# A change to a kernel

A Trainium2 kernel in Tile for eight cores. Each change is traced through the code before it is run; then its result is given, and at the end why.

## The inputs

From the reference program:

~~~python
kernel_name = 'mk_xattn_ffn_d1_seqx_r4_a83ddf'
~~~

The reference program's inputs, by name, type and shape, before any split over the cores:

~~~text
x: bfloat16 [8, 256, 256]
ctx_1024: bfloat16 [8, 120, 256]
L0_xattn_Wq: bfloat16 [256, 512]
L0_xattn_Wkv: bfloat16 [256, 1024]
L0_xattn_null_kv: bfloat16 [2, 64]
L0_xattn_ln_q_g: bfloat16 [512]
L0_xattn_ln_q_b: bfloat16 [512]
L0_xattn_ln_out_g: bfloat16 [512]
L0_xattn_ln_out_b: bfloat16 [512]
L0_xattn_Wout: bfloat16 [512, 256]
L0_ffn_norm_weight: bfloat16 [256]
L0_ffn_router_w: bfloat16 [8, 256]
L0_ffn_router_b: bfloat16 [8]
L0_ffn_fc1_w: bfloat16 [8, 1024, 256]
L0_ffn_fc1_b: bfloat16 [8, 1024]
L0_ffn_fc2_w: bfloat16 [8, 256, 1024]
L0_ffn_fc2_b: bfloat16 [8, 256]
~~~

## The kernel

This version passes the check below.

~~~python
from concourse import mybir
import concourse.bass as bass
A = mybir.AluOpType
F = mybir.ActivationFunctionType
AX = mybir.AxisListType
BF = mybir.dt.bfloat16
F32 = mybir.dt.float32
I32 = mybir.dt.int32
EPS = 1e-5
MESH = ("core_a", "core_b", "hbm")
GROUPS = [list(range(8))]
NIT = 6
def input_shard_spec():
    return {
        "x": (MESH, None, None),
        "ctx_1024": (MESH, None, None),
        "L0_ffn_fc1_w": (MESH, None, None),
        "L0_ffn_fc1_b": (MESH, None),
        "L0_ffn_fc2_w": (MESH, None, None),
        "L0_ffn_fc2_b": (MESH, None),
    }
def kernel(tc, ins, outs):
    nc = tc.nc
    with tc.sbuf_pool(name="sb", bufs=1) as sb, tc.psum_pool(name="pp", bufs=1) as pp, nc.allow_low_precision("exact small counts"):
        sh = {
            "pe": sb.tile([128, 256], F32, name="pe"),
            "pea": sb.tile([128, 8, 2], F32, name="pea"),
            "xa": sb.tile([128, 8, 512], BF, name="xa"),
            "slr": sb.tile([128, 8, 2], F32, name="slr"),
            "ya0": sb.tile([128, 8, 256], BF, name="ya0"),
            "ya1": sb.tile([128, 8, 256], BF, name="ya1"),
            **{f"fa{t}{q}": sb.tile([128, 8, 256], BF, name=f"fa{t}{q}") for t in range(2) for q in range(2)},
        }
        with tc.manual_schedule():
            with tc.collective(replica_groups=GROUPS, shared_outs=[t[:] for t in sh.values()], sems=len(sh)) as cc:
                build(tc, nc, sb, pp, ins, outs, sh, cc, dict(zip(sh, cc.sems)))
def build(tc, nc, sb, pp, ins, outs, sh, cc, sems):
    PE, V, S, G, D = nc.tensor, nc.vector, nc.scalar, nc.gpsimd, nc.sync
    x, ctx = ins["x"][0], ins["ctx_1024"][0]
    wq, wkv, nkv = ins["L0_xattn_Wq"], ins["L0_xattn_Wkv"], ins["L0_xattn_null_kv"]
    wout = ins["L0_xattn_Wout"]
    def sbt(name, shape, dt=BF):
        return sb.tile(shape, dt, name=name)
    def ps(bank, name, shape, dt=F32):
        return pp.tile(shape, dt, name=name, tag=f"bank{bank}")
    def mm(out, lhsT, rhs, start=True, stop=True):
        PE.matmul(out, lhsT, rhs, start=start, stop=stop)
    wqs = sbt("wqs", [128, 2, 512])
    S.dma_start(out=wqs[:], in_=wq[:, :].rearrange("(k p) f -> p k f", p=128))
    rowg = sbt("rowg", [4, 128])
    S.dma_start(out=rowg[:], in_=ins["L0_xattn_ln_out_g"][:].rearrange("(k p) -> k p", p=128))
    S.preload_act_table_set("natural_log_exp_and_others")
    xt = sbt("xt", [128, 2, 256])
    D.dma_start(out=xt[:], in_=x.rearrange("(t p) f -> p t f", p=128))
    cx = sbt("cx", [120, 256])
    D.dma_start(out=cx[:], in_=ctx)
    gqr = sbt("gqr", [128, 512])
    D.dma_start(out=gqr[:], in_=ins["L0_xattn_ln_q_g"][:].unsqueeze(0).to_broadcast([128, 512]))
    wo = sbt("wo", [128, 4, 256])
    D.dma_start(out=wo[:], in_=wout[:, :].rearrange("(k p) f -> p k f", p=128))
    wks = sbt("wks", [128, 2, 512])
    wvs = sbt("wvs", [128, 2, 512])
    D.dma_start(out=wks[:], in_=wkv[:, 0:512].rearrange("(k p) f -> p k f", p=128))
    nkr = sbt("nkr", [1, 2, 64])
    D.dma_start(out=nkr[:], in_=nkv[0:1, :].unsqueeze(1).to_broadcast([1, 2, 64]))
    bqr = sbt("bqr", [128, 512])
    D.dma_start(out=bqr[:], in_=ins["L0_xattn_ln_q_b"][:].unsqueeze(0).to_broadcast([128, 512]))
    D.dma_start(out=wvs[:], in_=wkv[:, 512:1024].rearrange("(k p) f -> p k f", p=128))
    vs = sbt("vs", [121, 8, 64])
    D.dma_start(out=vs[120:121, :, :], in_=nkv[1:2, :].unsqueeze(1).to_broadcast([1, 8, 64]))
    rbr = sbt("rbr", [128, 8])
    D.dma_start(out=rbr[:], in_=ins["L0_ffn_router_b"][:].unsqueeze(0).to_broadcast([128, 8]))
    f1 = sbt("f1", [128, 8, 256])
    D.dma_start(out=f1[:], in_=ins["L0_ffn_fc1_w"][0].rearrange("(k p) h -> p k h", p=128))
    f2 = sbt("f2", [128, 2, 1024])
    D.dma_start(out=f2[:], in_=ins["L0_ffn_fc2_w"][0].rearrange("(k p) f -> p k f", p=128))
    b1row = sbt("b1row", [4, 2, 128])
    D.dma_start(out=b1row[:], in_=ins["L0_ffn_fc1_b"][0].rearrange("(i a p) -> a i p", a=4, p=128))
    b2r = sbt("b2r", [128, 256])
    D.dma_start(out=b2r[:], in_=ins["L0_ffn_fc2_b"][:, :].to_broadcast([128, 256]))
    zb = sbt("zb", [128, 512])
    V.memset(zb[:], 0.0)
    def warm(k, n=256, bank=7):
        dm = ps(bank, "dm", [128, 512])
        for _ in range(k):
            mm(dm[:, 0:n], zb[:, 0:128], zb[:, 0:n])
    pi = sbt("pi", [128, 1], I32)
    G.iota(pi[:], pattern=[[0, 1]], base=0, channel_multiplier=1)
    jrow = sbt("jrow", [128, 16], F32)
    G.iota(jrow[:], pattern=[[1, 16]], base=0, channel_multiplier=0, allow_small_or_imprecise_dtypes=True)
    ones = sbt("ones", [128, 256])
    G.memset(ones[:], 1.0)
    ident = sbt("ident", [128, 128])
    G.affine_select(out=ident[:], in_=ones[:, 0:128], pattern=[[-1, 128]], compare_op=A.is_equal, fill=0.0, base=0, channel_multiplier=1)
    rows = sbt("rows", [8, 256])
    G.dma_start(out=rows[0:4, 0:128], in_=ins["L0_xattn_ln_out_b"][:].rearrange("(k p) -> k p", p=128))
    G.dma_start(out=rows[0:2, 128:256], in_=ins["L0_ffn_norm_weight"][:].rearrange("(k p) -> k p", p=128))
    rws = sbt("rws", [8, 256])
    G.dma_start(out=rws[:], in_=ins["L0_ffn_router_w"][:, :])
    epsc = sbt("epsc", [128, 2], F32)
    G.memset(epsc[:, 0:1], EPS)
    G.memset(epsc[:, 1:2], EPS * EPS)
    blk = sbt("blk", [128, 2])
    G.memset(blk[:], 0.0)
    G.memset(blk[0:64, 0:1], 0.125)
    G.memset(blk[64:128, 1:2], 0.125)
    onesf = sbt("onesf", [128, 128], F32)
    G.memset(onesf[:], 1.0)
    ctxbd = sbt("ctxbd", [128, 4, 128])
    G.memset(ctxbd[:], 0.0)
    ind = sbt("ind", [8, 4, 128])
    G.tensor_copy(ind[:].rearrange("h j (a d) -> h (j a) d", a=2), ident[0:8, 0:8].unsqueeze(2).to_broadcast([8, 8, 64]))
    ind4 = sbt("ind4", [4, 4, 128])
    pji = sbt("pji", [128, 1], I32)
    V.tensor_scalar(pji[:], pi[:], 15, None, A.bitwise_and)
    pf = sbt("pf", [128, 1], F32)
    V.tensor_copy(pf[:], pi[:])
    pj = sbt("pj", [128, 1], F32)
    V.tensor_copy(pj[:], pji[:])
    cid = sbt("cid", [128, 2], F32)
    V.tensor_scalar(cid[:, 0:1], pf[:], 1.0, None, A.add)
    V.tensor_scalar(cid[:, 1:2], pf[:], 129.0, None, A.add)
    mask16 = sbt("mask16", [128, 16])
    V.tensor_scalar(mask16[:], jrow[:], pj[:], None, A.is_equal)
    cst = sbt("cst", [128, NIT], F32)
    for i in range(NIT):
        st = 16.0 ** -(i + 1)
        sn = st / 16 if i + 1 < NIT else 0.0
        V.tensor_scalar(cst[:, i:i + 1], pj[:], sn - st, -st, A.mult, A.add)
    bas = sbt("bas", [128, NIT + 1], F32)
    V.tensor_scalar(bas[:, 0:1], pj[:], 1.0 / 16, None, A.mult)
    mc = sbt("mc", [128, NIT + 1], F32)
    V.memset(mc[:, 0:1], 0.0)
    warm(5, 512, 0)
    mvx = sbt("mvx", [128, 2, 2], F32)
    xc = [sbt(f"xc{t}", [128, 256]) for t in range(2)]
    st6 = [sbt(f"stx{t}", [128, 6], F32) for t in range(2)]
    for t in range(2):
        V.bn_stats(st6[t][:], xt[:, t, :])
    for t in range(2):
        V.bn_aggr(mvx[:, t, :], st6[t][:])
    for t in range(2):
        V.tensor_scalar(xc[t][:], xt[:, t, :], mvx[:, t, 0:1], None, A.subtract)
    wm = sbt("wm", [128, 2], F32)
    junk = sbt("junk", [128, 512])
    for k in range(2):
        S.activation(junk[:], wqs[:, k, :], F.Copy, scale=1.0 / 512, accum_out=wm[:, k:k + 1])
    pxT = ps(1, "pxT", [128, 2, 256], BF)
    for t in range(2):
        for h in range(2):
            PE.transpose(pxT[:, h, t * 128:(t + 1) * 128], xt[:, t, h * 128:(h + 1) * 128], ident[:])
    warm(1, 512, 0)
    prow = ps(2, "prow", [128, 32], BF)
    PE.transpose(prow[:, 0:4], rowg[:], ident[0:4, 0:4])
    pxc = ps(3, "pxc", [128, 2, 256], BF)
    for t in range(2):
        for h in range(2):
            PE.transpose(pxc[:, h, t * 128:(t + 1) * 128], xc[t][:, h * 128:(h + 1) * 128], ident[:])
    pcx = ps(4, "pcx", [128, 2, 120], BF)
    for k in range(2):
        PE.transpose(pcx[:, k, :], cx[:, k * 128:(k + 1) * 128], ident[0:120, 0:120])
    woT = sbt("woT", [128, 2, 512])
    def wo_t(bank, h):
        p = ps(bank, f"pwo{h}", [128, 512], BF)
        for j in range(4):
            PE.transpose(p[:, j * 128:(j + 1) * 128], wo[:, j, h * 128:(h + 1) * 128], ident[:])
        return p
    pwo0 = wo_t(5, 0)
    cxT = sbt("cxT", [128, 2, 120])
    xcT = [sbt(f"xcT{t}", [128, 2, 128]) for t in range(2)]
    xT = sbt("xT", [128, 2, 256])
    cols = sbt("cols", [128, 10], F32)
    wc = [sbt(f"wc{k}", [128, 512]) for k in range(2)]
    wcg = [sbt(f"wcg{k}", [128, 512]) for k in range(2)]
    epsq = sbt("epsq", [128, 2], F32)
    V.tensor_scalar(wc[0][:], wqs[:, 0, :], wm[:, 0:1], None, A.subtract)
    V.tensor_copy(xcT[0][:], pxc[:, :, 0:128])
    S.copy(xcT[1][:], pxc[:, :, 128:256])
    S.copy(cols[:, 0:4], prow[:, 0:4])
    V.tensor_scalar(wc[1][:], wqs[:, 1, :], wm[:, 1:2], None, A.subtract)
    V.tensor_copy(cxT[:], pcx[:])
    V.tensor_scalar(epsq[:], mvx[:, :, 1], EPS, EPS, A.add, A.mult)
    for k in range(2):
        V.tensor_tensor(wcg[k][:], wc[k][:], gqr[:], A.mult)
    q0 = [ps(6 + t, f"q0{t}", [128, 512]) for t in range(2)]
    for t in range(2):
        for k in range(2):
            mm(q0[t][:], xcT[t][:, k, :], wc[k][:], k == 0, k == 1)
    pwo1 = wo_t(3, 1)
    V.tensor_copy(woT[:, 0, :], pwo0[:])
    V.tensor_copy(woT[:, 1, :], pwo1[:])
    V.tensor_copy(xT[:], pxT[:])
    pk = ps(4, "pk", [128, 4, 128])
    nkf = nkr[:].rearrange("p a d -> p (a d)")
    for j in range(4):
        for k in range(2):
            mm(pk[:, j, 0:120], wks[:, k, j * 128:(j + 1) * 128], cxT[:, k, :], k == 0, k == 1)
    for j in range(4):
        mm(pk[:, j, 120:121], nkf, ones[0:1, 0:1])
    q1 = [ps((5, 0)[t], f"q1{t}", [128, 512]) for t in range(2)]
    for t in range(2):
        for k in range(2):
            mm(q1[t][:], xcT[t][:, k, :], wcg[k][:], k == 0, k == 1)
    gn = sbt("gn", [128, 8])
    dg = sbt("dg", [128, 4, 128])
    G.tensor_scalar(gn[:, 0:4], cols[:, 0:4], -1.0 / 512, None, A.mult)
    G.tensor_tensor(dg[:], ident[:].unsqueeze(1).to_broadcast([128, 4, 128]), cols[:, 0:4].unsqueeze(2).to_broadcast([128, 4, 128]), A.mult)
    G.tensor_copy(ind4[:], ident[0:4, 0:4].unsqueeze(2).to_broadcast([4, 4, 128]))
    PE.transpose(prow[:, 4:8], rows[0:4, 0:128], ident[0:4, 0:4])
    PE.transpose(prow[:, 8:10], rows[0:2, 128:256], ident[0:2, 0:2])
    for k in range(2):
        PE.transpose(prow[:, 16 + 8 * k:24 + 8 * k], rws[:, k * 128:(k + 1) * 128], ident[0:8, 0:8])
    pv = ps(3, "pv", [120, 512])
    for k in range(2):
        mm(pv[:], cxT[:, k, :], wvs[:, k, :], k == 0, k == 1)
    pwx = [ps(6, "pwx0", [128, 2, 256])]
    def project(j):
        o = pwx[j // 2][:, j % 2, :]
        for i in range(4):
            mm(o, gn[:, i:i + 1].to_broadcast([128, 128]), wo[:, i, :], i == 0, False)
        mm(o, dg[:, j, :], wo[:, j, :], False, True)
    project(0)
    project(1)
    ssq = sbt("ssq", [128, 2], F32)
    lnq = sbt("lnq", [128, 2], F32)
    aq = sbt("aq", [128, 2], F32)
    for t in range(2):
        S.activation(junk[:], q0[t][:], F.Square, accum_out=ssq[:, t:t + 1])
        S.activation(lnq[:, t:t + 1], ssq[:, t:t + 1], F.Ln, bias=epsq[:, t:t + 1], scale=1.0 / 512)
        S.activation(aq[:, t:t + 1], lnq[:, t:t + 1], F.Exp, scale=-0.5)
    u = [sbt(f"u{t}", [128, 8, 64], F32) for t in range(2)]
    mxq = [sbt(f"mxq{t}", [128, 8], F32) for t in range(2)]
    us = [sbt(f"us{t}", [128, 8, 64], F32) for t in range(2)]
    ex = [sbt(f"ex{t}", [128, 512]) for t in range(2)]
    exT = [sbt(f"exT{t}", [128, 4, 128]) for t in range(2)]
    nmk = sbt("nmk", [128, 4], F32)
    w1 = sbt("w1", [128, 2, 8], F32)
    w1hl = sbt("w1hl", [128, 2, 16])
    w1c = sbt("w1c", [128, 2, 8], F32)
    whl = sbt("whl", [128, 2, 16])
    wx = sbt("wx", [128, 4, 265])
    wlo = sbt("wlo", [128, 4, 8])
    ekT = sbt("ekT", [128, 4, 121])
    ek = sbt("ek", [121, 4, 128])
    pek = ps(7, "pek", [121, 4, 128], BF)
    for t in range(2):
        V.scalar_tensor_tensor(u[t][:].rearrange("p h d -> p (h d)"), q1[t][:], aq[:, t:t + 1], bqr[:], A.mult, A.add)
        if t == 0:
            V.tensor_reduce(nmk[:], pk[:, :, 0:121], AX.X, A.max, negate=True)
        V.tensor_reduce(mxq[t][:], u[t][:], AX.X, A.max)
    G.tensor_tensor(us[0][:], u[0][:], mxq[0][:].unsqueeze(2).to_broadcast([128, 8, 64]), A.subtract)
    S.copy(cols[:, 4:10], prow[:, 4:10])
    for k in range(2):
        S.activation(w1[:, k, :], prow[:, 16 + 8 * k:24 + 8 * k], F.Copy, scale=cols[:, 8 + k:9 + k])
    S.copy(vs[0:120, :, :].rearrange("p a b -> p (a b)"), pv[:])
    for j in range(4):
        S.activation(ekT[:, j, :], pk[:, j, 0:121], F.Exp, bias=nmk[:, j:j + 1])
        PE.transpose(pek[:, j, :], ekT[:, j, :], ident[:])
    G.tensor_copy(gn[:, 4:8], cols[:, 4:8])
    G.tensor_copy(w1hl[:, :, 0:8], w1[:])
    G.tensor_tensor(w1hl[:, :, 8:16], w1[:], w1hl[:, :, 0:8], A.subtract)
    G.memset(wx[:, :, 256:257], 1.0)
    S.copy(ek[:], pek[:])
    S.activation(ex[0][:], us[0][:].rearrange("p h d -> p (h d)"), F.Exp)
    pm = ps(2, "pm", [128, 8])
    for k in range(2):
        for c2 in range(2):
            mm(pm[:], ones[:, 0:128], w1hl[:, k, c2 * 8:(c2 + 1) * 8], k + c2 == 0, k + c2 == 2)
    V.scalar_tensor_tensor(w1c[:], pm[:].unsqueeze(1).to_broadcast([128, 2, 8]), -1.0 / 256, w1[:], A.mult, A.add)
    V.tensor_tensor(us[1][:], u[1][:], mxq[1][:].unsqueeze(2).to_broadcast([128, 8, 64]), A.subtract)
    G.tensor_copy(whl[:, :, 0:8], w1c[:])
    G.tensor_tensor(whl[:, :, 8:16], w1c[:], whl[:, :, 0:8], A.subtract)
    pbw = ps(5, "pbw", [128, 256])
    for j in range(4):
        mm(pbw[:], gn[:, 4 + j:5 + j].to_broadcast([128, 128]), wo[:, j, :], j == 0, j == 3)
    pcc = ps(1, "pcc", [128, 4, 128])
    vsf = vs[:].rearrange("p a b -> p (a b)")
    for j in range(4):
        mm(pcc[:, j, :], ek[:, j, :], vsf[:, j * 128:(j + 1) * 128])
    pks = ps(4, "pks", [128, 4])
    for j in range(4):
        mm(pks[:, j:j + 1], ek[:, j, :], ones[0:121, 0:1])
    pex = [None] * 2
    pex[0] = ps(0, "pex0", [128, 4, 128], BF)
    for j in range(4):
        PE.transpose(pex[0][:, j, :], ex[0][:, j * 128:(j + 1) * 128], ident[:])
    S.copy(exT[0][:], pex[0][:])
    S.activation(ex[1][:], us[1][:].rearrange("p h d -> p (h d)"), F.Exp)
    pZ = ps(7, "pZ", [128, 4, 8])
    for j in range(4):
        for h in range(2):
            for c2 in range(2):
                mm(pZ[:, j, :], woT[:, h, j * 128:(j + 1) * 128], whl[:, h, c2 * 8:(c2 + 1) * 8], h + c2 == 0, h + c2 == 2)
    Zs = sbt("Zs", [128, 4, 8], F32)
    Zhl = sbt("Zhl", [128, 2, 4, 8])
    gz = sbt("gz", [128, 4, 8], F32)
    pwx.append(ps(2, "pwx1", [128, 2, 256]))
    project(2)
    rks = sbt("rks", [128, 4], F32)
    V.reciprocal(rks[:], pks[:])
    for a in range(2):
        sl = slice(a * 64, (a + 1) * 64)
        V.tensor_tensor(ctxbd[sl, :, sl], pcc[sl, :, sl], rks[sl, :].unsqueeze(2).to_broadcast([64, 4, 64]), A.mult)
    pex[1] = ps(0, "pex1", [128, 4, 128], BF)
    for j in range(4):
        PE.transpose(pex[1][:, j, :], ex[1][:, j * 128:(j + 1) * 128], ident[:])
    S.copy(Zs[:], pZ[:])
    S.copy(wx[:, 0:2, 0:256], pwx[0][:])
    G.tensor_copy(Zhl[:, 0], Zs[:])
    G.tensor_tensor(Zhl[:, 1], Zs[:], Zhl[:, 0], A.subtract)
    G.tensor_tensor(gz[:], Zs[:], cols[:, 0:4].unsqueeze(2).to_broadcast([128, 4, 8]), A.mult)
    rden = [sbt(f"rden{t}", [128, 8]) for t in range(2)]
    rdT = [sbt(f"rdT{t}", [8, 128]) for t in range(2)]
    pnum, prd, prt, nums, pden = [None] * 2, [None] * 2, [None] * 2, [None] * 2, [None] * 2
    oT = [sbt(f"oT{t}", [128, 4, 128]) for t in range(2)]
    oq = [sbt(f"oq{t}", [128, 4, 128]) for t in range(2)]
    pm2 = ps(7, "pm2", [128, 8])
    for t in range(2):
        pden[t] = ps(4, f"pden{t}", [128, 8])
        for j in range(4):
            mm(pden[t][:, 2 * j:2 * j + 2], exT[t][:, j, :], blk[:])
        V.reciprocal(rden[t][:], pden[t][:])
        if t == 0:
            V.tensor_copy(exT[1][:], pex[1][:])
        pnum[t] = ps((3, 1)[t], f"pnum{t}", [128, 4, 128])
        for j in range(4):
            mm(pnum[t][:, j, :], ctxbd[:, j, :], exT[t][:, j, :])
        nums[t] = sbt(f"nums{t}", [128, 4, 128], F32)
        S.copy(nums[t][:], pnum[t][:])
        if t == 0:
            prt[0] = ps(0, "prt0", [8, 128], BF)
            PE.transpose(prt[0][:], rden[0][:], ident[:])
            V.tensor_copy(rdT[0][:], prt[0][:])
            for i in range(4):
                for c2 in range(2):
                    mm(pm2[:], gn[:, i:i + 1].to_broadcast([128, 128]), Zhl[:, c2, i, :], i + c2 == 0, i + c2 == 4)
    prt[1] = ps(4, "prt1", [8, 128], BF)
    PE.transpose(prt[1][:], rden[1][:], ident[:])
    V.tensor_copy(rdT[1][:], prt[1][:])
    project(3)
    for t in range(2):
        prd[t] = ps((6, 3)[t], f"prd{t}", [128, 4, 128])
        for j in range(4):
            mm(prd[t][:, j, :], ind[:, j, :], rdT[t][:])
    m2 = sbt("m2", [128, 8], F32)
    S.copy(m2[:], pm2[:])
    S.copy(wx[:, 2:4, 0:256], pwx[1][:])
    wxw = sbt("wxw", [128, 4, 8], F32)
    G.tensor_tensor(wxw[:], gz[:], m2[:].unsqueeze(1).to_broadcast([128, 4, 8]), A.add)
    G.tensor_copy(wx[:, :, 257:265], wxw[:])
    G.tensor_tensor(wlo[:], wxw[:], wx[:, :, 257:265], A.subtract)
    V.tensor_tensor(oT[0][:], nums[0][:], prd[0][:], A.mult)
    V.tensor_tensor(oT[1][:], nums[1][:], prd[1][:], A.mult)
    pxw = ps(7, "pxw", [128, 2, 8])
    for j in range(4):
        for c2 in range(2):
            mm(pxw[:], gn[:, 4 + j:5 + j].to_broadcast([128, 128]), Zhl[:, c2, j, :].unsqueeze(1).to_broadcast([128, 2, 8]), j + c2 == 0, False)
    for t in range(2):
        for h in range(2):
            for c2 in range(2):
                mm(pxw[:, t, :], xT[:, h, t * 128:(t + 1) * 128], whl[:, h, c2 * 8:(c2 + 1) * 8], False, t + h + c2 == 3)
    bw = sbt("bw", [128, 256], F32)
    xw = sbt("xw", [128, 2, 8], F32)
    S.copy(bw[:], pbw[:])
    for t in range(2):
        S.activation(oq[t][:], oT[t][:], F.Square)
    S.copy(xw[:], pxw[:])
    xb = sbt("xb", [128, 2, 256], F32)
    for t in range(2):
        G.tensor_tensor(xb[:, t, :], xt[:, t, :], bw[:], A.add)
    identf = sbt("identf", [128, 128], F32)
    G.affine_select(out=identf[:], in_=onesf[:], pattern=[[-1, 128]], compare_op=A.is_equal, fill=0.0, base=0, channel_multiplier=1)
    iotac = sbt("iotac", [128, 256])
    G.iota(iotac[:], pattern=[[1, 256]], base=1, channel_multiplier=0, allow_small_or_imprecise_dtypes=True)
    neg = sbt("neg", [128, 128])
    G.memset(neg[:], -1.0)
    tri0 = sbt("tri0", [128, 128])
    G.affine_select(out=tri0[:], in_=neg[:], pattern=[[-1, 128]], compare_op=A.is_gt, fill=0.0, base=0, channel_multiplier=1)
    tri = sbt("tri", [128, 128])
    G.affine_select(out=tri[:], in_=tri0[:], pattern=[[-1, 128]], compare_op=A.not_equal, fill=4096.0, base=0, channel_multiplier=1)
    wt = sbt("wt", [128, NIT, 16], F32)
    for i in range(NIT):
        G.memset(wt[:, i, :], 16.0 ** -(i + 1))
    x1 = [sbt(f"x1{t}", [128, 256], F32) for t in range(2)]
    mv1 = sbt("mv1", [128, 2, 2], F32)
    la = [sbt(f"la{t}", [128, 8], F32) for t in range(2)]
    lo_ = [sbt(f"lo{t}", [128, 8], F32) for t in range(2)]
    pr = [sbt(f"pr{t}", [128, 8], F32) for t in range(2)]
    pr16 = [sbt(f"pr16{t}", [128, 8, 16], F32) for t in range(2)]
    pra = sbt("pra", [128, 8, 2], F32)
    prb = sbt("prb", [128, 8, 2])
    xn = sbt("xn", [128, 2, 256])
    sm = [sbt(f"sm{t}", [128, 16], F32) for t in range(2)]
    s1 = [sbt(f"st1{t}", [128, 6], F32) for t in range(2)]
    py = []
    c = lambda t, k: sm[t][:, k:k + 1]
    for t in range(2):
        py.append(ps((0, 4)[t], f"py{t}", [128, 272]))
        for j in range(4):
            mm(py[t][:, 0:265], oT[t][:, j, :], wx[:, j, :], j == 0, False)
            mm(py[t][:, 257:265], oT[t][:, j, :], wlo[:, j, :], False, j == 3)
        for j in range(4):
            mm(py[t][:, 268:269], oq[t][:, j, :], ones[:, 0:1], j == 0, j == 3)
        V.tensor_scalar(c(t, 0), py[t][:, 256:257], 1.0 / 512, None, A.mult)
        V.tensor_tensor(c(t, 1), c(t, 0), c(t, 0), A.mult)
        V.scalar_tensor_tensor(c(t, 2), py[t][:, 268:269], 1.0 / 512, c(t, 1), A.mult, A.subtract)
        S.activation(c(t, 3), c(t, 2), F.Ln, bias=epsc[:, 0:1])
        S.activation(c(t, 4), c(t, 3), F.Exp, scale=-0.5)
    for t in range(2):
        V.scalar_tensor_tensor(x1[t][:], py[t][:, 0:256], c(t, 4), xb[:, t, :], A.mult, A.add)
        V.bn_stats(s1[t][:], x1[t][:])
        V.scalar_tensor_tensor(la[t][:], py[t][:, 257:265], c(t, 4), xw[:, t, :], A.mult, A.add)
        V.bn_aggr(mv1[:, t, :], s1[t][:])
        S.activation(c(t, 5), mv1[:, t, 1:2], F.Ln, scale=1.0 + EPS, bias=epsc[:, 1:2])
        S.activation(c(t, 6), c(t, 5), F.Exp, scale=-0.5)
    for t in range(2):
        V.scalar_tensor_tensor(lo_[t][:], la[t][:], c(t, 6), rbr[:], A.mult, A.add)
        V.tensor_reduce(c(t, 7), lo_[t][:], AX.X, A.max, negate=True)
        S.activation(pr[t][:], lo_[t][:], F.Exp, bias=c(t, 7), accum_out=c(t, 8))
    ppt = ps(3, "ppt", [128, 256])
    pT = sbt("pT", [128, 256], F32)
    for t in range(2):
        V.reciprocal(c(t, 9), c(t, 8))
        V.tensor_scalar(pr16[t][:], pr[t][:].unsqueeze(2).to_broadcast([128, 8, 16]), c(t, 9), None, A.mult)
        mm(ppt[:, t * 128:(t + 1) * 128], pr16[t][:].rearrange("p e c -> p (e c)"), identf[:])
        G.tensor_scalar(pra[:, :, t], pr[t][:], c(t, 9), None, A.mult)
    G.tensor_copy(prb[:], pra[:])
    S.copy(pT[:], ppt[:])
    S.preload_act_table_set("gelu_and_others")
    for t in range(2):
        V.tensor_scalar(xn[:, t, :], x1[t][:], mv1[:, t, 0:1], c(t, 6), A.subtract, A.mult)
    pe, pea, xa, slr = sh["pe"], sh["pea"], sh["xa"], sh["slr"]
    cc.remote_dma_broadcast_einops(pe[:], pT[:], remote_sem=sems["pe"], rearrange="R (S c) t -> S (R c) t")
    cc.remote_dma_broadcast_einops(pea[:], pra[:], remote_sem=sems["pea"], rearrange="R p S t -> S p R t")
    cc.remote_dma_broadcast_einops(xa[:], xn[:].rearrange("p t f -> p (t f)"), remote_sem=sems["xa"], repeat="R p f -> S p R f")
    f1T = sbt("f1T", [128, 2, 1024])
    f2T = sbt("f2T", [128, 8, 256])
    def f1t(h, pf1, ks):
        for k in ks:
            PE.transpose(pf1[:, k * 128:(k + 1) * 128], f1[:, k, h * 128:(h + 1) * 128], ident[:])
    def f2t(a, pf2, ks):
        for i in ks:
            k, h = divmod(i, 2)
            PE.transpose(pf2[:, k, h * 128:(h + 1) * 128], f2[:, h, (a * 4 + k) * 128:(a * 4 + k + 1) * 128], ident[:])
    pf1 = [ps(1 + h, f"pf1{h}", [128, 1024], BF) for h in range(2)]
    pf2 = [ps(5 + a, f"pf2{a}", [128, 4, 256], BF) for a in range(2)]
    f1t(0, pf1[0], range(8))
    S.activation(f1T[:, 0, :], pf1[0][:], F.Copy, scale=cols[:, 8:9])
    cc.wait_inc(sems["pe"], 16, acquire=[pe[:]])
    cnt = sbt("cnt", [128, NIT])
    j16 = sbt("j16", [128, 256])
    fill = [lambda: f1t(1, pf1[1], range(0, 8)),
            lambda: f2t(0, pf2[0], range(0, 8)),
            lambda: f2t(1, pf2[1], range(0, 8)),
            lambda: pbcs((0, 1)),
            lambda: pbcs((2, 3)),
            lambda: warm(3)]
    ph = [[None] * 2, [None] * 2]
    prs = [sbt(f"prs{g}", [128, 2, 2, 128]) for g in range(4)]
    def pbc(bank, g):
        p = ps(bank, f"ppb{g}", [128, 2, 2, 128])
        for i in range(4):
            e, t = 2 * g + i // 2, i % 2
            mm(p[:, i // 2, t, :], prb[:, e, t:t + 1].to_broadcast([128, 128]), ident[:])
        return p
    ppb = []
    def pbcs(gs):
        for g in gs:
            ppb.append(pbc((2, 5)[g % 2], g))
    for i in range(NIT):
        if i == 0:
            V.tensor_scalar(j16[:], pe[:], bas[:, 0:1], 0.0, A.is_ge, A.add, accum_out=cnt[:, 0:1])
        else:
            V.scalar_tensor_tensor(j16[:], pe[:], bas[:, i:i + 1], mc[:, i:i + 1].to_broadcast([128, 256]), A.subtract, A.is_ge, accum_out=cnt[:, i:i + 1])
        V.scalar_tensor_tensor(bas[:, i + 1:i + 2], bas[:, i:i + 1], mc[:, i:i + 1], cst[:, i:i + 1], A.add, A.add)
        pc = ps((0, 4)[i % 2], "pc", [128, 16])
        mm(pc[:], cnt[:, i:i + 1].to_broadcast([128, 128]), mask16[:])
        fill[i]()
        V.scalar_tensor_tensor(j16[:, 0:16], pc[:], 255.5, wt[:, i, :], A.is_ge, A.mult, accum_out=mc[:, i + 1:i + 2])
        if i == 0:
            S.activation(f1T[:, 1, :], pf1[1][:], F.Copy, scale=cols[:, 9:10])
        if i == 1:
            S.copy(f2T[:, 0:4, :], pf2[0][:])
        if i == 2:
            S.copy(f2T[:, 4:8, :], pf2[1][:])
        if i in (3, 4):
            for g in (2 * i - 6, 2 * i - 5):
                S.copy(prs[g][:], ppb[g][:])
    cc.wait_inc(sems["pea"], 16, acquire=[pea[:]])
    peaf = pea[:].rearrange("p b t -> p (b t)")
    sel = sbt("sel", [128, 16])
    V.scalar_tensor_tensor(sel[:], peaf, bas[:, NIT:NIT + 1], mc[:, NIT:NIT + 1].to_broadcast([128, 16]), A.subtract, A.is_ge)
    ptot = ps(3, "ptot", [128, 64])
    mm(ptot[:, 0:16], ones[:, 0:128], sel[:])
    mm(ptot[:, 16:32], tri[:], sel[:])
    scn = sbt("scn", [128, 16], F32)
    V.tensor_tensor_scan(scn[:], ones[:, 0:1].to_broadcast([128, 16]), ptot[:, 0:16], -4096.0, A.mult, A.add)
    slot = sbt("slot", [128, 8, 2], F32)
    slf = slot[:].rearrange("p b t -> p (b t)")
    V.tensor_tensor(slf, scn[:], ptot[:, 16:32], A.add)
    cc.remote_dma_broadcast_einops(slr[:], slot[:], remote_sem=sems["slr"], rearrange="R p S t -> S p R t")
    cc.wait_inc(sems["xa"], 16, acquire=[xa[:]])
    oh = [[sbt(f"oh{ct}{i}", [128, 128]) for i in range(16)] for ct in range(2)]
    pxe = [[ps(((0, 4), (2, 5))[ct][h], f"pxe{ct}{h}", [128, 128]) for h in range(2)] for ct in range(2)]
    xeT = [[sbt(f"xeT{ct}{h}", [128, 128]) for h in range(2)] for ct in range(2)]
    hT = [[sbt(f"hT{ct}{i}", [128, 4, 128]) for i in range(2)] for ct in range(2)]
    ye = [sbt(f"ye{ct}", [128, 256]) for ct in range(2)]
    slc = sbt("slc", [128, 8, 2])
    slb = [sbt(f"slb{g}", [128, 2, 2, 128]) for g in range(4)]
    st_ = [[sbt(f"st{ct}{g}", [128, 2, 2, 128]) for g in range(4)] for ct in range(2)]
    def gather(ct, tiles):
        for i in tiles:
            if i % 5 == 4:
                G.tensor_scalar(oh[ct][i][:], iotac[:, ct * 128:(ct + 1) * 128], slf[:, i:i + 1], None, A.is_equal)
        for i in tiles:
            if i % 5 != 4:
                V.tensor_scalar(oh[ct][i][:], iotac[:, ct * 128:(ct + 1) * 128], slf[:, i:i + 1], None, A.is_equal)
        for i in tiles:
            b, t = divmod(i, 2)
            for h in range(2):
                mm(pxe[ct][h][:], xa[:, b, t * 256 + h * 128:t * 256 + (h + 1) * 128], oh[ct][i][:], i == 0, i == 15)
        if tiles[-1] == 15:
            for h in range(2):
                S.copy(xeT[ct][h][:], pxe[ct][h][:])
    def bias1(ct, i):
        ph[ct][i] = ps((6, 1)[i], f"ph{ct}{i}", [128, 4, 128])
        mm(ph[ct][i][:].rearrange("p a t -> p (a t)"), b1row[:, i, :], ind4[:].rearrange("p a t -> p (a t)"), True, False)
    def fc1(ct):
        for i in range(2):
            if ct == 1:
                bias1(1, i)
            for a in range(4):
                k = 4 * i + a
                for h in range(2):
                    mm(ph[ct][i][:, a, :], f1T[:, h, k * 128:(k + 1) * 128], xeT[ct][h][:], False, a + h == 4)
            S.activation(hT[ct][i][:], ph[ct][i][:], F.Gelu)
    def fc2(ct):
        py2 = ps((0, 4)[ct], f"py2{ct}", [128, 256])
        for k in range(8):
            mm(py2[:], hT[ct][k // 4][:, k % 4, :], f2T[:, k, :], k == 0, k == 7)
        V.tensor_tensor(ye[ct][:], py2[:], b2r[:], A.add)
        ya = sh[f"ya{ct}"]
        cc.remote_dma_broadcast_einops(ya[:], ye[ct][:], remote_sem=sems[f"ya{ct}"], repeat="R p f -> S p R f")
    def bcast(g):
        pb = ps((7, 3)[g % 2], f"pb{g}", [128, 2, 2, 128])
        for i in range(4):
            e, t = 2 * g + i // 2, i % 2
            mm(pb[:, i // 2, t, :], slc[:, e, t:t + 1].to_broadcast([128, 128]), ident[:])
        S.copy(slb[g][:], pb[:])
    def onehot(g, ct):
        V.scalar_tensor_tensor(st_[ct][g][:], slb[g][:], cid[:, ct:ct + 1], prs[g][:], A.is_equal, A.mult)
    bias1(0, 0)
    bias1(0, 1)
    gather(0, range(0, 8))
    cc.wait_inc(sems["slr"], 16, acquire=[slr[:]])
    V.scalar_tensor_tensor(slc[:], slr[:], 256.5, slr[:], A.is_lt, A.mult)
    bcast(0)
    gather(0, range(8, 16))
    bcast(1)
    gather(1, range(0, 8))
    onehot(0, 0)
    onehot(1, 0)
    fc1(0)
    bcast(2)
    gather(1, range(8, 16))
    bcast(3)
    fc2(0)
    fc1(1)
    onehot(2, 0)
    onehot(3, 0)
    onehot(0, 1)
    fc2(1)
    for g in range(1, 4):
        onehot(g, 1)
    ws = sbt("ws", [128, 8, 2], F32)
    wsel = sbt("wsel", [128, 8, 2], F32)
    gsum = sbt("gsum", [128, 2], F32)
    rg = sbt("rg", [128, 2], F32)
    V.tensor_scalar(ws[:], slc[:], 0.5, None, A.is_gt)
    V.tensor_tensor(wsel[:], ws[:], prb[:], A.mult)
    for t in range(2):
        V.tensor_reduce(gsum[:, t:t + 1], wsel[:, :, t], AX.X, A.add)
    V.tensor_scalar(gsum[:], gsum[:], 1e-9, None, A.max)
    V.reciprocal(rg[:], gsum[:])
    pz = [ps((2, 5)[t], f"pz{t}", [128, 256]) for t in range(2)]
    fo = [sbt(f"fo{t}", [128, 256]) for t in range(2)]
    for ct in range(2):
        ya = sh[f"ya{ct}"]
        cc.wait_inc(sems[f"ya{ct}"], 16, acquire=[ya[:]])
        for t in range(2):
            for e in range(8):
                mm(pz[t][:], st_[ct][e // 2][:, e % 2, t, :], ya[:, e, :], ct + e == 0, ct == 1 and e == 7)
    for t in range(2):
        V.scalar_tensor_tensor(fo[t][:], pz[t][:], rg[:, t:t + 1], x1[t][:], A.mult, A.add)
        for q in range(2):
            fa, sl = sh[f"fa{t}{q}"], slice(q * 64, (q + 1) * 64)
            cc.remote_dma_broadcast_einops(fa[sl, :, :], fo[t][sl, :], remote_sem=sems[f"fa{t}{q}"], repeat="R p f -> S p R f")
    for t in range(2):
        for q in range(2):
            fa, sl = sh[f"fa{t}{q}"], slice(q * 64, (q + 1) * 64)
            cc.wait_inc(sems[f"fa{t}{q}"], 16, acquire=[fa[sl, :, :]])
            (S if q else D).dma_start(out=outs[0][:, t * 128 + q * 64:t * 128 + (q + 1) * 64, :].rearrange("b p f -> p b f"), in_=fa[sl, :, :])
~~~

## The check

Each version is built for the chip and then run in the instruction-level simulator with its race detector on. The run must end, and the outputs must be finite and agree with the reference within bounds. A version can fail by a data race, a semaphore race, a deadlock, NaN or inf, wrong values, a read of memory that it has not written, or a refusal by the build. The simulator fills memory that was never written with NaN and refuses most reads of bytes that still belong to an earlier tile. Tile gives a tile its slot at its first write; tiles of one tag take their slots in the order in which the code first writes them, while other ready work may be reordered; a deadlock over slots is found when the kernel is built. The race detector takes semaphore waits and drains, with what follows from them, as order. Queue order serves between TensorE's matmuls and transposes, except in the row-tile case below; on another engine it does not order a compute instruction's write after an earlier compute instruction's read, whatever the distance. It also counts as data races, when nothing orders them, two engines on one PSUM bank and 32-partition quadrant, reads included; two matmuls from different row tiles of one tiling mode into one bank and quadrant; and two Pool instructions in which different Q7 cores both read or both write the same 16 partitions, the cores being counted from each operand's start partition. A wait on an engine's compute instruction covers its earlier compute instructions. Most reads of SBUF or PSUM bytes last written under another tensor's name are refused, padding included.

## Change 1, to the kernel above

~~~diff
--- before.py
+++ after.py
@@ -54,10 +54,10 @@
     D.dma_start(out=xt[:], in_=x.rearrange("(t p) f -> p t f", p=128))
     cx = sbt("cx", [120, 256])
     D.dma_start(out=cx[:], in_=ctx)
+    wo = sbt("wo", [128, 4, 256])
+    D.dma_start(out=wo[:], in_=wout[:, :].rearrange("(k p) f -> p k f", p=128))
     gqr = sbt("gqr", [128, 512])
     D.dma_start(out=gqr[:], in_=ins["L0_xattn_ln_q_g"][:].unsqueeze(0).to_broadcast([128, 512]))
-    wo = sbt("wo", [128, 4, 256])
-    D.dma_start(out=wo[:], in_=wout[:, :].rearrange("(k p) f -> p k f", p=128))
     wks = sbt("wks", [128, 2, 512])
     wvs = sbt("wvs", [128, 2, 512])
     D.dma_start(out=wks[:], in_=wkv[:, 0:512].rearrange("(k p) f -> p k f", p=128))
@@ -165,7 +165,7 @@
         for j in range(4):
             PE.transpose(p[:, j * 128:(j + 1) * 128], wo[:, j, h * 128:(h + 1) * 128], ident[:])
         return p
-    pwo0 = wo_t(5, 0)
+    pwo0 = wo_t(0, 0)
     cxT = sbt("cxT", [128, 2, 120])
     xcT = [sbt(f"xcT{t}", [128, 2, 128]) for t in range(2)]
     xT = sbt("xT", [128, 2, 256])
@@ -177,6 +177,7 @@
     V.tensor_copy(xcT[0][:], pxc[:, :, 0:128])
     S.copy(xcT[1][:], pxc[:, :, 128:256])
     S.copy(cols[:, 0:4], prow[:, 0:4])
+    S.copy(woT[:, 0, :], pwo0[:])
     V.tensor_scalar(wc[1][:], wqs[:, 1, :], wm[:, 1:2], None, A.subtract)
     V.tensor_copy(cxT[:], pcx[:])
     V.tensor_scalar(epsq[:], mvx[:, :, 1], EPS, EPS, A.add, A.mult)
@@ -186,10 +187,14 @@
     for t in range(2):
         for k in range(2):
             mm(q0[t][:], xcT[t][:, k, :], wc[k][:], k == 0, k == 1)
+    q1 = [ps((5, 0)[t], f"q1{t}", [128, 512]) for t in range(2)]
+    V.tensor_copy(xT[:], pxT[:])
+    def q1mm(t):
+        for k in range(2):
+            mm(q1[t][:], xcT[t][:, k, :], wcg[k][:], k == 0, k == 1)
+    q1mm(0)
     pwo1 = wo_t(3, 1)
-    V.tensor_copy(woT[:, 0, :], pwo0[:])
     V.tensor_copy(woT[:, 1, :], pwo1[:])
-    V.tensor_copy(xT[:], pxT[:])
     pk = ps(4, "pk", [128, 4, 128])
     nkf = nkr[:].rearrange("p a d -> p (a d)")
     for j in range(4):
@@ -197,15 +202,13 @@
             mm(pk[:, j, 0:120], wks[:, k, j * 128:(j + 1) * 128], cxT[:, k, :], k == 0, k == 1)
     for j in range(4):
         mm(pk[:, j, 120:121], nkf, ones[0:1, 0:1])
-    q1 = [ps((5, 0)[t], f"q1{t}", [128, 512]) for t in range(2)]
-    for t in range(2):
-        for k in range(2):
-            mm(q1[t][:], xcT[t][:, k, :], wcg[k][:], k == 0, k == 1)
+    q1mm(1)
     gn = sbt("gn", [128, 8])
-    dg = sbt("dg", [128, 4, 128])
+    gw = sbt("gw", [128, 4, 256], F32)
+    mg = sbt("mg", [128, 256], F32)
     G.tensor_scalar(gn[:, 0:4], cols[:, 0:4], -1.0 / 512, None, A.mult)
-    G.tensor_tensor(dg[:], ident[:].unsqueeze(1).to_broadcast([128, 4, 128]), cols[:, 0:4].unsqueeze(2).to_broadcast([128, 4, 128]), A.mult)
-    G.tensor_copy(ind4[:], ident[0:4, 0:4].unsqueeze(2).to_broadcast([4, 4, 128]))
+    for a in range(2):
+        G.tensor_tensor(gw[:, 2 * a:2 * a + 2, :], wo[:, 2 * a:2 * a + 2, :], cols[:, 2 * a:2 * a + 2].unsqueeze(2).to_broadcast([128, 2, 256]), A.mult)
     PE.transpose(prow[:, 4:8], rows[0:4, 0:128], ident[0:4, 0:4])
     PE.transpose(prow[:, 8:10], rows[0:2, 128:256], ident[0:2, 0:2])
     for k in range(2):
@@ -213,14 +216,11 @@
     pv = ps(3, "pv", [120, 512])
     for k in range(2):
         mm(pv[:], cxT[:, k, :], wvs[:, k, :], k == 0, k == 1)
-    pwx = [ps(6, "pwx0", [128, 2, 256])]
-    def project(j):
-        o = pwx[j // 2][:, j % 2, :]
-        for i in range(4):
-            mm(o, gn[:, i:i + 1].to_broadcast([128, 128]), wo[:, i, :], i == 0, False)
-        mm(o, dg[:, j, :], wo[:, j, :], False, True)
-    project(0)
-    project(1)
+    pmg = ps(6, "pmg", [128, 256])
+    for i in range(4):
+        mm(pmg[:], gn[:, i:i + 1].to_broadcast([128, 128]), wo[:, i, :], i == 0, i == 3)
+    def project(a):
+        G.tensor_tensor(wx[:, 2 * a:2 * a + 2, 0:256], gw[:, 2 * a:2 * a + 2, :], mg[:].unsqueeze(1).to_broadcast([128, 2, 256]), A.add)
     ssq = sbt("ssq", [128, 2], F32)
     lnq = sbt("lnq", [128, 2], F32)
     aq = sbt("aq", [128, 2], F32)
@@ -248,11 +248,12 @@
         if t == 0:
             V.tensor_reduce(nmk[:], pk[:, :, 0:121], AX.X, A.max, negate=True)
         V.tensor_reduce(mxq[t][:], u[t][:], AX.X, A.max)
+    S.copy(mg[:], pmg[:])
+    project(0)
     G.tensor_tensor(us[0][:], u[0][:], mxq[0][:].unsqueeze(2).to_broadcast([128, 8, 64]), A.subtract)
     S.copy(cols[:, 4:10], prow[:, 4:10])
     for k in range(2):
         S.activation(w1[:, k, :], prow[:, 16 + 8 * k:24 + 8 * k], F.Copy, scale=cols[:, 8 + k:9 + k])
-    S.copy(vs[0:120, :, :].rearrange("p a b -> p (a b)"), pv[:])
     for j in range(4):
         S.activation(ekT[:, j, :], pk[:, j, 0:121], F.Exp, bias=nmk[:, j:j + 1])
         PE.transpose(pek[:, j, :], ekT[:, j, :], ident[:])
@@ -260,6 +261,8 @@
     G.tensor_copy(w1hl[:, :, 0:8], w1[:])
     G.tensor_tensor(w1hl[:, :, 8:16], w1[:], w1hl[:, :, 0:8], A.subtract)
     G.memset(wx[:, :, 256:257], 1.0)
+    project(1)
+    S.copy(vs[0:120, :, :].rearrange("p a b -> p (a b)"), pv[:])
     S.copy(ek[:], pek[:])
     S.activation(ex[0][:], us[0][:].rearrange("p h d -> p (h d)"), F.Exp)
     pm = ps(2, "pm", [128, 8])
@@ -294,8 +297,6 @@
     Zs = sbt("Zs", [128, 4, 8], F32)
     Zhl = sbt("Zhl", [128, 2, 4, 8])
     gz = sbt("gz", [128, 4, 8], F32)
-    pwx.append(ps(2, "pwx1", [128, 2, 256]))
-    project(2)
     rks = sbt("rks", [128, 4], F32)
     V.reciprocal(rks[:], pks[:])
     for a in range(2):
@@ -305,7 +306,6 @@
     for j in range(4):
         PE.transpose(pex[1][:, j, :], ex[1][:, j * 128:(j + 1) * 128], ident[:])
     S.copy(Zs[:], pZ[:])
-    S.copy(wx[:, 0:2, 0:256], pwx[0][:])
     G.tensor_copy(Zhl[:, 0], Zs[:])
     G.tensor_tensor(Zhl[:, 1], Zs[:], Zhl[:, 0], A.subtract)
     G.tensor_tensor(gz[:], Zs[:], cols[:, 0:4].unsqueeze(2).to_broadcast([128, 4, 8]), A.mult)
@@ -315,36 +315,39 @@
     oT = [sbt(f"oT{t}", [128, 4, 128]) for t in range(2)]
     oq = [sbt(f"oq{t}", [128, 4, 128]) for t in range(2)]
     pm2 = ps(7, "pm2", [128, 8])
-    for t in range(2):
-        pden[t] = ps(4, f"pden{t}", [128, 8])
+    def den(t):
+        pden[t] = ps((4, 0)[t], f"pden{t}", [128, 8])
         for j in range(4):
             mm(pden[t][:, 2 * j:2 * j + 2], exT[t][:, j, :], blk[:])
         V.reciprocal(rden[t][:], pden[t][:])
-        if t == 0:
-            V.tensor_copy(exT[1][:], pex[1][:])
+    def num(t):
         pnum[t] = ps((3, 1)[t], f"pnum{t}", [128, 4, 128])
         for j in range(4):
             mm(pnum[t][:, j, :], ctxbd[:, j, :], exT[t][:, j, :])
         nums[t] = sbt(f"nums{t}", [128, 4, 128], F32)
         S.copy(nums[t][:], pnum[t][:])
-        if t == 0:
-            prt[0] = ps(0, "prt0", [8, 128], BF)
-            PE.transpose(prt[0][:], rden[0][:], ident[:])
-            V.tensor_copy(rdT[0][:], prt[0][:])
-            for i in range(4):
-                for c2 in range(2):
-                    mm(pm2[:], gn[:, i:i + 1].to_broadcast([128, 128]), Zhl[:, c2, i, :], i + c2 == 0, i + c2 == 4)
-    prt[1] = ps(4, "prt1", [8, 128], BF)
-    PE.transpose(prt[1][:], rden[1][:], ident[:])
-    V.tensor_copy(rdT[1][:], prt[1][:])
-    project(3)
-    for t in range(2):
+    def rdt(t):
+        prt[t] = ps((4, 0)[t], f"prt{t}", [8, 128], BF)
+        PE.transpose(prt[t][:], rden[t][:], ident[:])
+        V.tensor_copy(rdT[t][:], prt[t][:])
+    def rdx(t):
         prd[t] = ps((6, 3)[t], f"prd{t}", [128, 4, 128])
         for j in range(4):
             mm(prd[t][:, j, :], ind[:, j, :], rdT[t][:])
+    den(0)
+    num(0)
+    V.tensor_copy(exT[1][:], pex[1][:])
+    rdt(0)
+    den(1)
+    num(1)
+    for i in range(4):
+        for c2 in range(2):
+            mm(pm2[:], gn[:, i:i + 1].to_broadcast([128, 128]), Zhl[:, c2, i, :], i + c2 == 0, i + c2 == 4)
+    rdx(0)
+    rdt(1)
+    rdx(1)
     m2 = sbt("m2", [128, 8], F32)
     S.copy(m2[:], pm2[:])
-    S.copy(wx[:, 2:4, 0:256], pwx[1][:])
     wxw = sbt("wxw", [128, 4, 8], F32)
     G.tensor_tensor(wxw[:], gz[:], m2[:].unsqueeze(1).to_broadcast([128, 4, 8]), A.add)
     G.tensor_copy(wx[:, :, 257:265], wxw[:])
@@ -370,6 +373,7 @@
         G.tensor_tensor(xb[:, t, :], xt[:, t, :], bw[:], A.add)
     identf = sbt("identf", [128, 128], F32)
     G.affine_select(out=identf[:], in_=onesf[:], pattern=[[-1, 128]], compare_op=A.is_equal, fill=0.0, base=0, channel_multiplier=1)
+    G.tensor_copy(ind4[:], ident[0:4, 0:4].unsqueeze(2).to_broadcast([4, 4, 128]))
     iotac = sbt("iotac", [128, 256])
     G.iota(iotac[:], pattern=[[1, 256]], base=1, channel_multiplier=0, allow_small_or_imprecise_dtypes=True)
     neg = sbt("neg", [128, 128])
@@ -401,18 +405,27 @@
             mm(py[t][:, 257:265], oT[t][:, j, :], wlo[:, j, :], False, j == 3)
         for j in range(4):
             mm(py[t][:, 268:269], oq[t][:, j, :], ones[:, 0:1], j == 0, j == 3)
+    def var0(t):
         V.tensor_scalar(c(t, 0), py[t][:, 256:257], 1.0 / 512, None, A.mult)
         V.tensor_tensor(c(t, 1), c(t, 0), c(t, 0), A.mult)
         V.scalar_tensor_tensor(c(t, 2), py[t][:, 268:269], 1.0 / 512, c(t, 1), A.mult, A.subtract)
         S.activation(c(t, 3), c(t, 2), F.Ln, bias=epsc[:, 0:1])
         S.activation(c(t, 4), c(t, 3), F.Exp, scale=-0.5)
-    for t in range(2):
+    def res(t):
         V.scalar_tensor_tensor(x1[t][:], py[t][:, 0:256], c(t, 4), xb[:, t, :], A.mult, A.add)
+    def stat(t):
         V.bn_stats(s1[t][:], x1[t][:])
         V.scalar_tensor_tensor(la[t][:], py[t][:, 257:265], c(t, 4), xw[:, t, :], A.mult, A.add)
         V.bn_aggr(mv1[:, t, :], s1[t][:])
         S.activation(c(t, 5), mv1[:, t, 1:2], F.Ln, scale=1.0 + EPS, bias=epsc[:, 1:2])
         S.activation(c(t, 6), c(t, 5), F.Exp, scale=-0.5)
+    var0(0)
+    res(0)
+    var0(1)
+    stat(0)
+    res(1)
+    stat(1)
+    warm(6, 512)
     for t in range(2):
         V.scalar_tensor_tensor(lo_[t][:], la[t][:], c(t, 6), rbr[:], A.mult, A.add)
         V.tensor_reduce(c(t, 7), lo_[t][:], AX.X, A.max, negate=True)
@@ -501,8 +514,8 @@
     cc.remote_dma_broadcast_einops(slr[:], slot[:], remote_sem=sems["slr"], rearrange="R p S t -> S p R t")
     cc.wait_inc(sems["xa"], 16, acquire=[xa[:]])
     oh = [[sbt(f"oh{ct}{i}", [128, 128]) for i in range(16)] for ct in range(2)]
-    pxe = [[ps(((0, 4), (2, 5))[ct][h], f"pxe{ct}{h}", [128, 128]) for h in range(2)] for ct in range(2)]
-    xeT = [[sbt(f"xeT{ct}{h}", [128, 128]) for h in range(2)] for ct in range(2)]
+    pxe = [ps((0, 2)[ct], f"pxe{ct}", [128, 2, 128]) for ct in range(2)]
+    xeT = [sbt(f"xeT{ct}", [128, 2, 128]) for ct in range(2)]
     hT = [[sbt(f"hT{ct}{i}", [128, 4, 128]) for i in range(2)] for ct in range(2)]
     ye = [sbt(f"ye{ct}", [128, 256]) for ct in range(2)]
     slc = sbt("slc", [128, 8, 2])
@@ -518,24 +531,21 @@
         for i in tiles:
             b, t = divmod(i, 2)
             for h in range(2):
-                mm(pxe[ct][h][:], xa[:, b, t * 256 + h * 128:t * 256 + (h + 1) * 128], oh[ct][i][:], i == 0, i == 15)
+                mm(pxe[ct][:, h, :], xa[:, b, t * 256 + h * 128:t * 256 + (h + 1) * 128], oh[ct][i][:], False, i + h == 16)
         if tiles[-1] == 15:
-            for h in range(2):
-                S.copy(xeT[ct][h][:], pxe[ct][h][:])
+            S.copy(xeT[ct][:], pxe[ct][:])
     def bias1(ct, i):
-        ph[ct][i] = ps((6, 1)[i], f"ph{ct}{i}", [128, 4, 128])
+        ph[ct][i] = ps(((6, 1), (4, 5))[ct][i], f"ph{ct}{i}", [128, 4, 128])
         mm(ph[ct][i][:].rearrange("p a t -> p (a t)"), b1row[:, i, :], ind4[:].rearrange("p a t -> p (a t)"), True, False)
     def fc1(ct):
         for i in range(2):
-            if ct == 1:
-                bias1(1, i)
             for a in range(4):
                 k = 4 * i + a
                 for h in range(2):
-                    mm(ph[ct][i][:, a, :], f1T[:, h, k * 128:(k + 1) * 128], xeT[ct][h][:], False, a + h == 4)
+                    mm(ph[ct][i][:, a, :], f1T[:, h, k * 128:(k + 1) * 128], xeT[ct][:, h, :], False, a + h == 4)
             S.activation(hT[ct][i][:], ph[ct][i][:], F.Gelu)
     def fc2(ct):
-        py2 = ps((0, 4)[ct], f"py2{ct}", [128, 256])
+        py2 = ps((0, 2)[ct], f"py2{ct}", [128, 256])
         for k in range(8):
             mm(py2[:], hT[ct][k // 4][:, k % 4, :], f2T[:, k, :], k == 0, k == 7)
         V.tensor_tensor(ye[ct][:], py2[:], b2r[:], A.add)
@@ -549,8 +559,12 @@
         S.copy(slb[g][:], pb[:])
     def onehot(g, ct):
         V.scalar_tensor_tensor(st_[ct][g][:], slb[g][:], cid[:, ct:ct + 1], prs[g][:], A.is_equal, A.mult)
+    mm(pxe[0][:].rearrange("p a t -> p (a t)"), zb[0:1, 0:128], zb[0:1, 0:256], True, False)
     bias1(0, 0)
     bias1(0, 1)
+    mm(pxe[1][:].rearrange("p a t -> p (a t)"), zb[0:1, 0:128], zb[0:1, 0:256], True, False)
+    bias1(1, 0)
+    bias1(1, 1)
     gather(0, range(0, 8))
     cc.wait_inc(sems["slr"], 16, acquire=[slr[:]])
     V.scalar_tensor_tensor(slc[:], slr[:], 256.5, slr[:], A.is_lt, A.mult)
@@ -559,19 +573,19 @@
     bcast(1)
     gather(1, range(0, 8))
     onehot(0, 0)
-    onehot(1, 0)
     fc1(0)
-    bcast(2)
     gather(1, range(8, 16))
-    bcast(3)
     fc2(0)
     fc1(1)
-    onehot(2, 0)
-    onehot(3, 0)
+    onehot(1, 0)
     onehot(0, 1)
+    onehot(1, 1)
     fc2(1)
-    for g in range(1, 4):
-        onehot(g, 1)
+    bcast(2)
+    bcast(3)
+    for ct in range(2):
+        for g in (2, 3):
+            onehot(g, ct)
     ws = sbt("ws", [128, 8, 2], F32)
     wsel = sbt("wsel", [128, 8, 2], F32)
     gsum = sbt("gsum", [128, 2], F32)
@@ -582,14 +596,19 @@
         V.tensor_reduce(gsum[:, t:t + 1], wsel[:, :, t], AX.X, A.add)
     V.tensor_scalar(gsum[:], gsum[:], 1e-9, None, A.max)
     V.reciprocal(rg[:], gsum[:])
-    pz = [ps((2, 5)[t], f"pz{t}", [128, 256]) for t in range(2)]
+    pz = [ps((6, 1)[t], f"pz{t}", [128, 256]) for t in range(2)]
     fo = [sbt(f"fo{t}", [128, 256]) for t in range(2)]
+    def combine(ct, t, es):
+        for e in es:
+            mm(pz[t][:], st_[ct][e // 2][:, e % 2, t, :], sh[f"ya{ct}"][:, e, :], ct + e == 0, ct == 1 and e == 7)
     for ct in range(2):
         ya = sh[f"ya{ct}"]
         cc.wait_inc(sems[f"ya{ct}"], 16, acquire=[ya[:]])
         for t in range(2):
-            for e in range(8):
-                mm(pz[t][:], st_[ct][e // 2][:, e % 2, t, :], ya[:, e, :], ct + e == 0, ct == 1 and e == 7)
+            combine(ct, t, range(8)) if ct else combine(0, t, range(4))
+        if ct == 0:
+            for t in range(2):
+                combine(0, t, range(4, 8))
     for t in range(2):
         V.scalar_tensor_tensor(fo[t][:], pz[t][:], rg[:, t:t + 1], x1[t][:], A.mult, A.add)
         for q in range(2):
~~~

### Trace

1. The diff, hunk by hunk.
 - The `wo` load moves ahead of `gqr`.
 - `pwo0` goes from bank 5 to bank 0, and its copy into `woT[:, 0, :]` moves from V to S.
 - `q1mm(0)` runs before `pwo1`, and `q1mm(1)` after `pk`. The `xT` copy comes earlier.
 - `dg`, `pwx0` and `pwx1` go. New are `gw` and `mg` (F32) and `pmg` in bank 6; `project` becomes a Pool add into `wx`.
 - The `vs` copy comes later. `ind4` is written after `identf`.
 - The softmax tail splits into `den/num/rdt/rdx`, with `pden` and `prt` in banks (4, 0).
 - The norm becomes `var0/res/stat`, plus `warm(6, 512)` in bank 7.
 - `pxe[ct]` becomes one [128,2,128] tile in bank 0 or 2, opened by a zero matmul. `ph1` goes to banks 4 and 5, `py2` to (0, 2), `pz` to (6, 1).
 - `onehot`, `bcast` and the combine are reordered.

2. Early bank 0. The first writes in order are: two `dm`, `pwo0`, `q1[1]`, `pex0`, `pex1`, `pden1`, `prt1`, `py0`. Does `q1[1]` wait on a read that comes behind it? `S.copy(woT[:, 0, :], pwo0[:])` sits before the q0 matmuls and needs only the transposes. `pex0` follows `u[1]`, which reads `q1[1]`; `pex1` follows `S.copy(exT[0][:], pex[0][:])`. `den(1)` follows `V.tensor_copy(exT[1][:], pex[1][:])`, which is also its own input. `prt1` needs the reciprocal of `pden1`, issued in `den(1)`. `py0` needs the `rdT[1]` copy. No cycle.

3. Banks 5 and 3. Bank 5 now starts with `q1[0]`, then `pbw`, which follows `u[0]`. The `q1` tiles are declared early but take slots at first write, so `q1[1]` does not get ahead of `pwo0`. Bank 3 runs `pxc`, `pwo1`, `pv`, `pnum0`, `prd1`, `ppt`, `ptot`, `pb1`, `pb3`. The `pv` read moved later, but it still precedes both `S.copy(ek[:], pek[:])` and `pnum0`. `vsf` is read in the `pcc` matmuls after that copy. `prd1` needs the `nums[0]` copy, issued in `num(0)`. These close.

4. Bank 6: `q0[0]`, `pmg`, `prd0`, `pf2` a=1, `ph00`, `pz0`. `pmg` is written in code before the Square that reads `q0[0]`. Can that block for ever? PE stalls at `pmg`; the Square on S needs `q0[0]`, finished earlier on PE, and `epsq` from V. Nothing ahead of the Square on S needs PE work behind `pmg`: the prior S copies read `pxc`, `prow[:, 0:4]` and `pwo0`, all issued before. Then `S.copy(mg[:], pmg[:])` comes after the Squares. It closes.

5. The value of `wx`. Before, block j was the sum over i of gn_i^T wo_i plus diag(g_j) wo_j. Now `pmg` is that same sum, identical on each partition (start at i=0, stop at i=3), and `gw` is wo times g. `project(0)` adds blocks 0 and 1, `project(1)` blocks 2 and 3, so columns 0:256 of all four blocks are written. Column 256 has the memset, and 257:265 comes from `wxw`. The closure reads `wx` only when called, after `wx = sbt(...)`. `mg` is SBUF, so no Pool operand is PSUM. All operands start at partition 0, so each Q7 core keeps its own 16 partitions. `gw` and `mg` less `dg` add 4 KiB, and the tiles listed total far below 208 KiB.

6. `ind4` is read only in `bias1`; its write after `identf` comes well earlier in code and Tile makes the semaphore. `dg` and `pwx` have no remaining reader.

7. Tail run by hand. V: `rden[0]`, exT[1], `rdT[0]`, `rden[1]`, `rdT[1]`. PE: den0, num0, prt0, den1, num1, pm2, prd0, prt1, prd1. prt0 in bank 4 follows the reciprocal of `pden0`; num1 in bank 1 follows the two `ctxbd` multiplies that read `pcc`. `pm2` in bank 7 follows `S.copy(Zs[:], pZ[:])`. Every wait points backward.

8. Norm. `res(0)` on V waits for S to give c(0,4); S has its inputs from `var0(0)`. `var0(1)` and `stat(0)` follow without a back edge. Does the new warm-up overwrite a live bank 7 tile? `S.copy(xw[:], pxw[:])` is issued earlier and is the last reader, so the slot is free; the later warm-up and `pb0` follow on the tag. `zb` was memset at the start.

9. The shared accumulator. `pxe[0]` gets `mm(..., zb[0:1, 0:128], zb[0:1, 0:256], True, False)`: K=1, M=128, N=256, which clears the bank's bits, writes zeros and sets bits over all 256 columns and 128 partitions. The gathers then use start=False for i=0 (both h), i=7, i=15. With h=0 and h=1 in one bank, a start in each would clear the other's bits, as the Trainium skill's PSUM page says; here only the zero matmul has it. The stop condition `i + h == 16` fires once, at i=15, h=1, the last; that page says the last flag has no effect. Row tiles: the K=1 operand starts at partition 0, and the others use all 128 rows, so no two different row tiles of one mode meet in the bank. Interleaved `bias1` matmuls go to banks 6, 1, 4, 5, never 0 or 2.

10. Late slots. Bank 0: the `pc` of i=4 was read by V before `pxe0`. Bank 2: `ppb2` is copied into `prs[2]` at i=4 before `pxe1`. Bank 4: the `pc` of i=5 is read before `ph10`. Bank 5: `ppb3` is copied before `ph11`. `py20` follows the `xeT[0]` copy, and `py21` in bank 2 the `xeT[1]` copy issued in `gather(1, range(8, 16))`. `ph1` opens before fc1(0), holding banks 4 and 5, which nothing else asks for until Gelu. `pz` in banks 6 and 1 follows the two Gelus of ct=0.

11. One-hots and combine. All pairs (g, ct) are issued: (0,0), (1,0), (0,1), (1,1), then g=2,3 for both ct. `bcast(2)` in bank 7 follows the `slb[0]` copy, `bcast(3)` in bank 3 that of `slb[1]`. Combine: ct=0 does e 0..3 for t=0 and 1, then 4..7, then ct=1 does 0..7; start only at ct+e=0, stop at the last, with the two t in separate banks, so no start wipes another sum. `wait_inc` on `ya` precedes the reads, and its count of 16 is unchanged.

12. Weighing: no fault is found. The riskiest new access is the start=False gather into half of `pxe[ct]`; the zero matmul over the full 256 columns closes it. The slot order of banks 0 and 6 is next and closes by steps 2 and 4. The forecast is a pass.

Verdict before the run: it passes the check (chance of passing: 88 in 100).

### Result

The version passed the check.

## Why change 1 passed

A near version read memory that it had not written, or went out of bounds:

~~~text
concourse.bass_interp.WorkerFailure: Worker process crashed during simulation: 1 (exit code 1), 2 (exit code 1), 3 (exit code 1), 4 (exit code 1), 5 (exit code 1), 6 (exit code 1), 7 (exit code 1), 8 (exit code 1)
Worker 1 raised RuntimeError: Attempt to read data for sbuf tensor mg_297 (id: 73) accessed memory that's uninitialized
(The other workers' errors are in this exception's `raised`, and on stderr.)
~~~

From that version to this one:

~~~diff
--- before.py
+++ after.py
@@ -249,7 +249,7 @@
             V.tensor_reduce(nmk[:], pk[:, :, 0:121], AX.X, A.max, negate=True)
         V.tensor_reduce(mxq[t][:], u[t][:], AX.X, A.max)
+    S.copy(mg[:], pmg[:])
     project(0)
     G.tensor_tensor(us[0][:], u[0][:], mxq[0][:].unsqueeze(2).to_broadcast([128, 8, 64]), A.subtract)
-    S.copy(mg[:], pmg[:])
     S.copy(cols[:, 4:10], prow[:, 4:10])
     for k in range(2):
~~~

The easiest place to break is the new buffer `mg`. `def project(a)` only defines the add; the Pool instruction that reads `mg[:]` is traced where `project(0)` is called. `S.copy(mg[:], pmg[:])` stands directly above that call, so Tile sees write then read and makes the Pool add wait for ScalarE. The copy in turn follows the four matmuls that fill `pmg`.

The near version has the same lines with the copy two instructions lower. There the first read of `mg` comes before any write in code order, so no write exists for it to depend on; the later copy could only be ordered after that read. Its message, "sbuf tensor mg_297 ... accessed memory that's uninitialized", names that buffer. Only the two `project` calls read `mg`, and `project(1)` comes after the copy in both versions, so `project(0)` is the reader. The deciding rule, that a dependency runs from an earlier-traced write to a later read, rests on the code order and the message.

The other new risk is the shared `pxe[ct]` bank. The zero matmul with `True, False` covers all 256 columns once, and every gather matmul passes start `False`, so neither half clears the other's bits; the Trainium skill's PSUM page gives that rule.

On a chip. No chip run of this version is shown, and a pass in the simulator leaves that open.

The trace in hindsight. The forecast was right. One detail is false: step 4 says that the Square needs `epsq` from V, but `epsq` is the bias of the Ln that follows; the Square needs only `q0[0]`, so the step's conclusion stands. Step 9 closes the largest structural risk: one opening matmul, no start in the gathers, and a stop only at i=15, h=1. The slot orders in steps 2 to 4, 7 and 10 recount correctly, as do the 4 KiB in step 5 (4096 + 1024 - 1024 bytes) and step 11's pairs.

The gap is in step 5: it says "`mg` is SBUF" and follows `wx`, but never sets the write of `mg` against the call `project(0)`, which is where the near version broke. Step 4 mentions the copy only for the bank 6 slot, and step 12 names other places as riskiest. The pass settles the slot questions, since a deadlock over slots is found when the kernel is built.

To carry over. When a helper defined earlier reads a new buffer, check each call site, not the definition: the line that fills the buffer must stand above the first call.
